# A change to a kernel

A Trainium2 kernel in raw Bass. Each change is traced through the code before it is run; then its result is given, and at the end why.

## The kernel

This version passes the check below. Parts that the changes do not touch are left out, as marked.

~~~python
import math
from contextlib import ExitStack
import numpy as np
import concourse.bass as bass
from concourse import mybir
P = 128
F = 96
CH = 4
TE = CH * P
RING = 4
GT = 7
GC = GT * P
EDGE_DIM = 4
MSG_EPS = 1e-7
EPS = 1e-5
BIG = 1e38
HC = 8
DST_BUFS = 5
LAST_ROUNDS = 3
PARTS = 3
AK = PARTS * PARTS * EDGE_DIM
# ... lines 22 to 44 left out
    def do(self, instruction):
        self.n += 1
        instruction.then_inc(self.semaphore, 1)
        self.eng.wait_ge(self.semaphore, self.base + self.n)
def build(nc, n_edges, x_in, chunk_last_in, node_rows_in, dst_cols_in, dst_before_in, dst_seq_in, src_cols_in, node_cols_in, next_row_in,
# ... lines 50 to 56 left out
    ET = edge_tiles(n_edges)
    EI = ET // RING
    EP = ET * TE
    NT = node_tiles(n_nodes)
    NG = NT // GT
    NP = NT * P
    FULL = n_nodes // P
    REST = n_nodes - FULL * P
    SEQ = EP // P
    CN = EP // P
    CB = math.ceil(CN / P)
    assert CN <= P * HC
# ... lines 69 to 71 left out
    assert n_nodes < NP and EXT == 2 and TE <= 2048 and JOBS == 51 and SLOTS == 4
    PARTS_F = PARTS * F
# ... lines 74 to 78 left out
    assert LATE > 0 and SCATTERS > EARLY
    FIRST_ROUNDS = 7
    ROWS_DONE = [1 + math.ceil((min((i + 1) * P * CH, SCATTERS) - EARLY) / BATCH) for i in range(EXT)]
    assert ROWS_DONE[-1] == BATCHES + 1
    ctx = ExitStack()
    with ctx:
        def sb(name, shape, t=f32):
            return ctx.enter_context(nc.sbuf_tensor(name, shape, t))
        def dram(name, shape, t=f32):
            return nc.dram_tensor(name, shape, t, kind="Internal").ap()
        def sem(name):
            return ctx.enter_context(nc.semaphore(name))
        def ring_sems(name):
            return [sem(f"{name}{s}") for s in range(RING)]
        def sems(suffix, names):
            return {n: sem(f"{n}_{suffix}") for n in names.split()}
# ... lines 95 to 97 left out
        rank_dram = dram("rank_dram", [EP], i8)
        attr_parts = dram("attr_parts", [PARTS * EDGE_DIM, EP], bf16)
        key_dram = dram("key_dram", [EP])
# ... lines 101 to 104 left out
        flag_dram = dram("flag_dram", [EP], i8)
        caps_dram = dram("caps_dram", [EP + 1], bf16)
        soft_sums_all = dram("soft_sums", [EP + 1, 2 * F])
        sums_all = dram("sums", [EP + 1, F])
        soft_sums, sums = soft_sums_all[0:EP, :], sums_all[0:EP, :]
# ... lines 110 to 112 left out
        caps_t = caps_dram[1:EP + 1].rearrange("(t e) -> t e", e=2 * TE)
# ... lines 114 to 124 left out
        x_sb = sb("x_sb", [P, NT, F])
        hidden = sb("hidden", [P, NP])
        h_sb = hidden[:, 0:NT * F].rearrange("p (k f) -> p k f", f=F)
        node_feat = hidden[0:F, :]
        z_sb = hidden[:, 0:NT * F].rearrange("p (k f) -> p k f", f=F)
# ... lines 130 to 140 left out
        assert 0 < FIRST_ENDS < NG and (NG - FIRST_ENDS) * GT * 2 * F <= RINGS_END
# ... lines 142 to 144 left out
        def parts_of(tensor):
            used = [0]
            def part(parts, width):
                used[0] += width
                assert used[0] <= tensor.shape[1], (used[0], tensor.shape)
                return tensor[0:parts, used[0] - width:used[0]]
            return part
# ... lines 152 to 165 left out
        parts_of_y = [t[:, 0:KB * PARTS_F // 2].bitcast(bf16).rearrange("p (b c f) -> p b c f", c=PARTS, f=F)
# ... lines 167 to 182 left out
        assert GC <= 2 * GT * F
# ... lines 184 to 187 left out
        attr_bf = [first(P, EP * EDGE_DIM // P // 2).bitcast(bf16) for _ in range(PARTS)]
        split = parts_of(second)
        attr_f, attr_rest = split(P, EP * EDGE_DIM // P), split(P, EP * EDGE_DIM // P)
        w_rest = sb("w_rest", [AK, F])
        w_part = [sb(f"w_part{i}", [AK, F], bf16) for i in range(PARTS)]
# ... lines 193 to 196 left out
        chunk_last, bits = setup(P, HC).bitcast(i32), setup(P, HC).bitcast(i32)
        last_lo, last_hi = setup(P, HC // 2).bitcast(bf16), setup(P, HC // 2).bitcast(bf16)
# ... lines 199 to 207 left out
        iota_lo = setup(P, P * HC // 2).bitcast(bf16).rearrange("p (n c) -> p n c", c=HC)
        iota_hi = setup(P, NT * HC // 2).bitcast(bf16).rearrange("p (n c) -> p n c", c=HC)
# ... lines 210 to 236 left out
        early_cols = slice(0, (CH - 1) * P)
        own_cols = slice((CH - 1) * P, CH * P)
# ... lines 239 to 243 left out
        hot_lo = setup(P, P * HC // 2).bitcast(bf16).rearrange("p (n c) -> p n c", c=HC)
        hot_hi = setup(P, NT * HC // 2).bitcast(bf16).rearrange("p (n c) -> p n c", c=HC)
# ... lines 246 to 259 left out
        w_conv = [sb(f"w_conv{i}", [F + 1, 2 * F]) for i in range(CONVS)]
        whole, mixed_in, moments = sb("whole", [P, 2, F]), sb("mixed_in", [P, 2, F]), sb("moments", [P, 2, 6])
        centre, root_of = sb("centre", [P, 2, 2]), sb("root_of", [P, 2])
        layer_out = sb("layer_out", [P, 2, F])
        turned_in = sb("turned_in", [F + 1, 2, P])
        floor_of, above = sb("floor_of", [F, 2, P]), sb("above", [F, 2, P])
        spare = sb("spare", [P, 2])
        rest1, rest2 = sb("rest1", [P, F]), sb("rest2", [P, F])
        packed = late
        pack_rest1, pack_rest2 = [packed(P, PACK * F).rearrange("p (k f) -> p k f", f=F) for _ in range(2)]
        pack_out = packed(P, 2 * PACK * F).rearrange("p (b k f) -> p b k f", b=2, f=F)
        turned_pack = hidden[0:F + 1, NT * F:NT * F + 2 * PACK * P].rearrange("p (b n) -> p b n", b=2)
        ps = ctx.enter_context(nc.psum_tensor("ps", [P, 8, 512], f32))
        def bank(b, parts=P, width=512):
# ... lines 274 to 279 stand in the diff
        weigh_ps = weigh_words.bitcast(bf16)
        def node_major(b):
            return ps[:, b:b + 2, :].rearrange("p b (k n) -> p (b k) n", n=P)
        def features_bank(g):
            return feature_major(6 * (g % 2))
        def feature_major(b):
            return ps[0:F, b:b + 2, :].rearrange("p b n -> p (b n)")[:, 0:GC]
        weights_landed, x_landed = sem("weights_landed"), sem("x_landed")
        cols_landed, seq_landed = sem("cols_landed"), sem("seq_landed")
        pool_step, consts_made = sem("pool_step"), sem("consts_made")
# ... lines 290 to 296 stand in the diff
        ranks_summed, ranks_made = sem("ranks_summed"), sem("ranks_made")
        starts_made = sem("starts_made")
        lasts_landed, lasts_ready, lasts_summed, chunk_found = (
            sem("lasts_landed"), sem("lasts_ready"), sem("lasts_summed"),
            sem("chunk_found"))
        rows_landed = [sem(f"rows_landed{h}") for h in range(math.ceil(NG / 2))]
        summed_up_to, shifted, deg_made, prefix_summed = (
            sem("summed_up_to"), sem("shifted"), sem("deg_made"), sem("prefix_summed"))
        index_made, relu_made = sem("index_made"), sem("relu_made")
        coefs_made, ef_bias_summed = sem("coefs_made"), sem("ef_bias_summed")
        diags_made, rows_spread = sem("diags_made"), sem("rows_spread")
        idx_landed = sem("idx_landed")
        flags_landed, attr_landed, ranks_landed = [
            [sem(f"{name}{h}") for h in range(RING // 2)]
# ... lines 311 to 314 left out
        ends_landed = [sem(f"ends_landed{b}") for b in range(2)]
        first_ends_stored = sem("first_ends_stored")
        dst_stored = [sem(f"dst_stored{b}") for b in range(2)]
        var_summed, rooted = sem("var_summed"), sem("rooted")
        coef_var_made, coef_rooted = sem("coef_var_made"), sem("coef_rooted")
        EDGE = "turned summed back copied"
        edge = [sems(f"e{p}", EDGE + {SOFT: " hid hrelu squared maxed scored parted expd weighed wrapped",
                                      MESSAGE: " hid hrelu squared relued placed counted"}[kind])
                for p, kind in enumerate(PASSES)]
        node = [sems(f"n{p}", "copied mixed normed kept taken"
                     + {SOFT: " prepared turned turned2 copied2 src_made src_kept dst_made dst_kept stored",
                        MESSAGE: " nh_made nh_kept nh_squared"}[kind])
                for p, kind in enumerate(PASSES)]
        cells_in_landed, cells_made, joint_cells_made = sem("cells_in_landed"), sem("cells_made"), sem("joint_cells_made")
        keys_turned, keys_kept, keys_stored = sem("keys_turned"), sem("keys_kept"), sem("keys_stored")
        keys_landed = [sem(f"keys_landed{h}") for h in range(RING // 2)]
        zeros_made, adj_cleared, marked, redirected, joint_ones_made = (
            sem("zeros_made"), sem("adj_cleared"), sem("marked"), sem("redirected"), sem("joint_ones_made"))
        adj_made = [sem(f"adj_made{s}") for s in range(RING)]
        constants_kept = sem("constants_kept")
        late_redirected = sem("late_redirected")
        late_made, adj_ready = [sem(f"late_made{b}") for b in range(2)], sem("adj_ready")
        joint_landed, links_landed, linked = sem("joint_landed"), sem("links_landed"), sem("linked")
        held = sem("held")
        elsewhere_made = sem("elsewhere_made")
        slot_landed = [sem(f"slot_landed{s}") for s in range(SLOTS)]
        out_landed = [sem(f"out_landed{b}") for b in range(2)]
# ... lines 342 to 369 left out
        def over_groups(eng, lead, lag, last=None, chain=None, steps=0, late=False):
# ... lines 371 to 375 left out
            with eng.Fori(1, NG - 1) as g:
# ... lines 377 to 384 left out
                assert not chain or chain.n == steps, chain.n
# ... lines 386 to 390 left out
        def over_jobs(step, eng, chain=None, steps=0, jobs=JOBS, head=EXT + 1 + SLOTS):
# ... lines 392 to 396 left out
            assert head + rounds * SLOTS == tail
            with eng.Fori(0, rounds) as u:
# ... lines 399 to 402 left out
                assert not chain or chain.n == SLOTS * steps, chain.n
# ... lines 404 to 407 left out
        def over_first_jobs(step, eng, between):
# ... lines 409 to 418 left out
            assert (tail - middle) % SLOTS == 0
# ... lines 420 to 442 left out
        def _(sp):
            sp.dma_start(chunk_last, chunk_last_in).then_inc(lasts_landed, 16)
            sp.dma_start(attr_f, attr_in.rearrange("(p j) -> p j", p=P)).then_inc(attr_in_landed, 16)
            sp.dma_start(x_sb[:, 0:FULL, :], x_in[0:FULL * P, :].rearrange("(k p) f -> p k f", p=P)).then_inc(x_landed, 16)
            sp.wait_ge(consts_made, 1)
            sp.dma_start(x_sb[0:REST, FULL, :], x_in[FULL * P:n_nodes, :]).then_inc(x_landed, 16)
            sp.dma_start(w_edge[:, :], w_edge_in).then_inc(attr_in_landed, 16)
            sp.dma_start(seq_now, dst_seq_in[1:1 + EP].rearrange("(p j) -> p j", p=P)).then_inc(seq_landed, 16)
            sp.dma_start(seq_before, dst_seq_in[0:EP].rearrange("(p j) -> p j", p=P)).then_inc(seq_landed, 16)
            sp.dma_start(seq_int, dst_cols_in).then_inc(cols_landed, 16)
            sp.dma_start(before_int, dst_before_in).then_inc(cols_landed, 16)
            sp.dma_start(src_cols, src_cols_in).then_inc(idx_landed, 16)
            sp.wait_ge(relu_made, 1)
            sp.dma_start(relu_table.rearrange("(k p) f -> p k f", p=P), hidden[:, 0:NT * F].rearrange(
                "p (k f) -> p k f", f=F)).then_inc(soft_stored, 16)
            for i in range(PARTS):
                sp.wait_ge(attr_cast, i + 1)
                sp.dma_start(attr_parts[i * EDGE_DIM:(i + 1) * EDGE_DIM, :].rearrange("a e -> (a e)").rearrange("(p j) -> p j", p=P),
                             attr_bf[i]).then_inc(soft_stored, 16)
            sp.wait_ge(w_split, 1)
# ... lines 463 to 469 stand in the diff
            sp.dma_start(flag_dram.rearrange("(p j) -> p j", p=P), flag8).then_inc(later_stored, 16)
            sp.dma_start(dst_table[NP:NP + P, :], s_row[:, :]).then_inc(later_stored, 16)
            sp.dma_start(soft_sums_all[EP:EP + 1, 0:F], ones[0:1, 0:F]).then_inc(later_stored, 16)
            sp.dma_start(soft_sums_all[EP:EP + 1, F:2 * F], s_row[0:1, :]).then_inc(later_stored, 16)
            sp.dma_start(sums_all[EP:EP + 1, :], s_row[0:1, :]).then_inc(later_stored, 16)
            sp.wait_ge(ranks_made, 1)
            for b in range(CB):
                m = min(P, CN - b * P)
                sp.dma_start(rank_dram[b * P * P:(b * P + m) * P].rearrange("(c e) -> c e", e=P), rank8[0:m, b, :])\
                  .then_inc(later_stored, 16)
            sp.wait_ge(soft_stored, 16 * SOFT_STORES)
            ranks_t = rank_dram.rearrange("(t e) -> t e", e=2 * TE)
            keys_t = key_dram.rearrange("(t e) -> t e", e=2 * TE)
            def clear(tile, h):
                sp.dma_start(adj_halves[bass.ds(tile, 1), :, h, :].rearrange("a p c -> (a p) c"), zeros)\
                  .then_inc(adj_cleared, 16)
            for p, kind in enumerate(PASSES):
# ... lines 487 to 489 left out
                def load(u, h):
# ... lines 491 to 498 left out
                    sp.dma_start(attr[:, s:s + 2, :].rearrange("p s e -> p (s e)"),
                                 attr_parts[:, bass.ds(t * TE, 2 * TE)].unsqueeze(0).to_broadcast([PARTS, PARTS * EDGE_DIM, 2 * TE]))\
                      .then_inc(attr_landed[h], 16)
                    if kind == MESSAGE:
                        wait(sp, e["counted"], t + 2 - RING)
                        sp.dma_start(keys[:, s:s + 2, :].rearrange("p s e -> p (s e)"),
                                     keys_t[one, :].to_broadcast([P, 2 * TE])).then_inc(keys_landed[h], 16)
                    if kind == SOFT:
                        wait(sp, e["maxed"], t + 2 - RING)
                        sp.dma_start(caps[:, s:s + 2, :].rearrange("p s e -> p (s e)"),
                                     caps_t[one, :].to_broadcast([F, 2 * TE])).then_inc(flags_landed[h], 16)
                        clear(u, h)
                    else:
                        wait(sp, e["summed"], t + 2 - RING)
                        sp.dma_start(flags[:, s:s + 2, :].rearrange("p s e -> p (s e)"),
                                     flag_t[one, :].to_broadcast([F, 2 * TE])).then_inc(flags_landed[h], 16)
                        wait(sp, e["turned"], t + 2 - RING)
                        sp.dma_start(ranks[:, s:s + 2, :].rearrange("p s e -> p (s e)"),
                                     ranks_t[one, :].to_broadcast([P, 2 * TE])).then_inc(ranks_landed[h], 16)
# ... lines 518 to 583 left out
                    joint = isinstance(j, int) and j < EXT
                    at = NT + j if joint else j - EXT
                    width = NT if joint else KB
                    tile = adj[at, :, 0:width * P] if isinstance(at, int) else \
                        adj[bass.ds(at, 1), :, :].rearrange("a p c -> (a p) c")
                    sp.dma_start(slots[:, lane, 0:width, :].rearrange("p b n -> p (b n)"), tile).then_inc(slot_landed[lane], 16)
                over_jobs(fill, sp)
            for b in range(2):
                sp.wait_ge(out_landed[b], 16 * len(range(b, NT, 2)))
        @block.gpsimd
        def _(pool):
            chain = Chain(pool, pool_step)
            nc.gpsimd.memset(x_sb[:, FULL:NT, :], 0.0).then_inc(consts_made, 1)
            def iota(t, pattern, step):
# ... lines 598 to 604 stand in the diff
            nc.gpsimd.memset(ones_bf[:, :], 1.0)
            nc.gpsimd.memset(s_row[:, :], 0.0)
            nc.gpsimd.memset(ident[:, :], 0.0)
            nc.gpsimd.memset(shift, 0.0)
            nc.gpsimd.memset(tri_bf[:, :], 1.0)
            chain.do(nc.gpsimd.memset(tri[:, :], 1.0))
            nc.gpsimd.affine_select(out=tri[:, :], in_=tri[:, :], compare_op=ALU.is_ge, fill=0.0, base=0,
                                    pattern=[[1, P]], channel_multiplier=-1)
            nc.gpsimd.affine_select(out=ident[:, :], in_=ident[:, :], compare_op=ALU.not_equal, fill=1.0, base=0,
                                    pattern=[[-1, P]], channel_multiplier=1)
            nc.gpsimd.affine_select(out=shift, in_=shift, compare_op=ALU.not_equal, fill=1.0, base=1,
                                    pattern=[[-1, P]], channel_multiplier=1)
            chain.do(nc.gpsimd.affine_select(out=tri_bf[:, :], in_=tri_bf[:, :], compare_op=ALU.is_ge, fill=0.0, base=0,
                                             pattern=[[1, P]], channel_multiplier=-1))
            nc.gpsimd.affine_select(out=shift, in_=shift, compare_op=ALU.not_equal, fill=1.0, base=1 - P,
                                    pattern=[[-1, P]], channel_multiplier=1)
            nc.gpsimd.memset(tri_bf[0:1, :], 0.0).then_inc(consts_made, 1)
# ... lines 622 to 627 left out
            iota(iota_p[:, :], [[0, 1]], 1)
            nc.gpsimd.iota(elsewhere[:, :, :], pattern=[[P * NOW, RING], [P, NOW]], base=CELLS, channel_multiplier=1)
            nc.gpsimd.iota(joint_row[:, :], pattern=[[1, ET]], base=NP, channel_multiplier=0,
                           allow_small_or_imprecise_dtypes=True)
            nc.gpsimd.iota(joint_block[:, :], pattern=[[1, EXT]], base=NT, channel_multiplier=0,
                           allow_small_or_imprecise_dtypes=True).then_inc(consts_made, 1)
            pool.wait_ge(chunk_found, 1)
# ... lines 635 to 640 left out
            for p, kind in enumerate(PASSES):
# ... lines 642 to 724 left out
                                in_=copies_late[:, c:c + 1], in_offset=None).then_inc(late_made[i % 2], 16)
                        if i:
                            batch_done(i - 1)
                    batch_done(BATCHES - 1)
                if kind == SOFT:
                    nc.gpsimd.iota(elsewhere_late[:, :], pattern=[[P, LATE]], base=CELLS + RING * NOW * P,
                                   channel_multiplier=1).then_inc(elsewhere_made, 1)
                    for g in range(NG):
                        pool.wait_ge(n["dst_kept"], g + 1)
                        wait_for_destinations(pool, g - 2)
                        for k in range(GT):
                            at = dst_row[:, g * GT + k:g * GT + k + 1]
                            pool.indirect_dma_start(out=dst_table, out_offset=bass.IndirectOffsetOnAxis(ap=at, axis=0),
                                                    in_=dst_bufs[g % DST_BUFS][:, k, :], in_offset=None)\
# ... lines 739 to 753 stand in the diff
                                 start=True, stop=True)
            for h in range(2):
                last = nc.tensor.matmul(bank(2 + h, 1, CN // 2), ones_bf[:, :], starts[:, h * CN // 2:(h + 1) * CN // 2],
                                        start=True, stop=True)
            last.then_inc(ranks_summed, 1)
            pe.wait_ge(summed_up_to, 1)
            nc.tensor.matmul(bank(7, P, NT), shift, up_to, start=True, stop=True).then_inc(shifted, 1)
            pe.wait_ge(deg_made, 1)
            pe.wait_ge(ranks_made, 1)
            nc.tensor.matmul(bank(3, P, NT), tri[:, :], has[:, :], start=True, stop=True)
            nc.tensor.matmul(bank(4, P, NT), ones[:, :], has[:, :], start=True, stop=True).then_inc(prefix_summed, 1)
            pe.wait_ge(soft_stored, 16 * SOFT_STORES)
            pe.wait_ge(weights_landed, 16 * WEIGHTS)
            for p, kind in enumerate(PASSES):
# ... lines 768 to 774 left out
                def turn(u, s):
# ... lines 776 to 778 left out
                    for c in range(CH):
                        last = nc.tensor.transpose(ps[0:F, s % 2, c * P:(c + 1) * P], src_rows[:, s, c, :], ident[:, :])
                    last.then_inc(e["turned"], 1)
                def score(u, s):
# ... lines 783 to 790 left out
                    for c in range(CH):
                        at = slice(c * P, (c + 1) * P)
                        nc.tensor.matmul(ps[0:F, s % 2, at], src_rows[:, s, c, :], ident[:, :], start=False, stop=False)
                        last = nc.tensor.matmul(ps[0:F, s % 2, at], dst_rows[:, s, c, :], rank_hot[:, s % 2, at],
                                                start=False, stop=c == CH - 1)
                    last.then_inc(e["turned"], 1)
                def turn_back(u, s):
# ... lines 798 to 800 left out
                    for r, b in ((sum_ring, 2), (num_ring, 3)) if kind == SOFT else ((sum_ring, 2 + s % 2),):
                        for c in range(CH):
                            last = nc.tensor.transpose(ps[:, b, c * F:(c + 1) * F],
# ... lines 804 to 872 left out
                if kind == SOFT:
# ... lines 874 to 887 left out
                    for b in range(CB):
                        m = min(P, CN - b * P)
                        last = nc.tensor.transpose(ps[0:m, 6 + b // 4, (b % 4) * P:(b % 4 + 1) * P],
# ... lines 891 to 925 left out
            for g in range(PACKS + 1):
                if g < PACKS:
                    pe.wait_ge(node[-1]["kept"], (pack_end(0, g) - 1) // GT + 1)
                    turn_pack(0, g, lambda k: x_sb[:, k, :])
# ... lines 930 to 954 left out
            def link_pack(g):
                wait(pe, conv["posted"], two_packs_back(0, g))
                for k in pack_tiles(g):
                    at = k % PACK * F
                    for e in range(EXT):
                        for c in range(PARTS):
                            last = nc.tensor.matmul(bank(g % 2)[:, at:at + F], links[:, k, e, :], y[:, NT + e, c, :],
                                                    start=e == 0 and c == 0, stop=e == EXT - 1 and c == PARTS - 1)
# ... lines 963 to 988 left out
                            turn_into(to, k, side, layer_out[:, side, :])
                        if follows and s == project_at:
                            project_into(to, k, side)
                        if first and q == 1:
                            wait_for_packs(1, s)
                        if first and q > 1 and s >= NT - 2:
                            pe.wait_ge(conv["split"], q * NT + s + 1)
                        if isinstance(j, int) and j == EXT and s >= NT:
                            pe.wait_ge(conv["extended"], q * EXT + s - NT + 1)
                        last = nc.tensor.matmul(bank(b, P, PARTS_F), slots[:, lane, s, :],
                                                y[:, s, :, :].rearrange("p c f -> p (c f)"), start=s == 0,
                                                stop=s == (NT if joint else KB) - 1)
                    last.then_inc(conv["summed_up"], 1)
                over_jobs(sum_up, pe)
# ... lines 1003 to 1011 stand in the diff
                act.dma_start(W[n][F:F + 1, :], rows_in[k:k + 1, :]).then_inc(weights_landed, 16)
            for k in range(CONVS):
                act.dma_start(w_conv[k][:, :], convs_in[k, :, :]).then_inc(weights_landed, 16)
            for k, n in enumerate(COLUMNS):
# ... lines 1016 to 1022 stand in the diff
                nc.scalar.activation(var[:, :], var[:, :], ACT.Sqrt, bias=eps[0:F, :]).then_inc(coef_rooted, 1)
            for p, kind in enumerate(PASSES):
                e, n = edge[p], node[p]
                if kind == MESSAGE:
                    coef_root(1)
                wait_for_tables(act, p)
                def valid_edges(u, s):
                    return max(0, min(TE, n_edges - (u * RING + s) * TE)) if isinstance(u, int) else TE
                def relu_and_stats(o, i, bias, total, squares, t, v, done, squared):
                    wait(act, squared, t)
                    if v < TE:
                        last = nc.scalar.activation(o[:, v:TE], i[:, v:TE], ACT.Relu, bias=bias)
                    if v:
                        last = nc.scalar.activation(o[:, 0:v], i[:, 0:v], ACT.Relu, bias=bias, accum_out=total[:, bass.ds(t, 1)])
# ... lines 1037 to 1043 left out
                def copy_back(u, s):
# ... lines 1045 to 1047 left out
                    if kind == SOFT:
                        if u == EI - LAST_ROUNDS and s == 0:
                            act.wait_ge(later_stored, 16 * LATER_STORES)
                        for half, b in ((0, 2), (1, 3)):
                            last = nc.scalar.activation(out_ring[:, s, :, half * F:(half + 1) * F],
                                                        bank(b, P, CH * F).rearrange("p (c f) -> p c f", f=F), ACT.Copy)
# ... lines 1054 to 1057 left out
                    else:
                        o = out_ring[:, s, 0:CH // 2, :].rearrange("p c f -> p (c f)")
                        nc.scalar.activation(o, bank(2 + s % 2, P, CH * F), ACT.Copy).then_inc(e["copied"], 1)
# ... lines 1061 to 1100 left out
                def keep(g):
                    act.wait_ge(n["normed"], g + 1)
                    nc.scalar.activation(of_group(x_sb, g), ng, ACT.Copy).then_inc(n["kept"], 1)
# ... lines 1104 to 1106 left out
                def copy_turned(g):
                    wait(act, n["mixed"], g)
                    act.wait_ge(n["turned"], g + 1)
                    nc.scalar.activation(fa[0:F, :], feature_major(0), ACT.Copy).then_inc(n["copied"], 1)
                def copy_result(g):
                    act.wait_ge(n["turned2"], g + 1)
                    nc.scalar.activation(node_feat[:, g * GC:(g + 1) * GC], feature_major(2), ACT.Copy).then_inc(n["copied2"], 1)
                def keep_sources(g):
                    act.wait_ge(n["src_made"], g + 1)
                    wait(act, n["stored"], g * 16)
                    nc.scalar.activation(xg, node_major(6)[:, 0:GT, 0:F], ACT.Copy).then_inc(n["src_kept"], 1)
                def keep_destinations(g):
                    act.wait_ge(n["dst_made"], g + 1)
                    wait_for_destinations(act, g - DST_BUFS)
                    nc.scalar.activation(dst_bufs[g % DST_BUFS], node_major(6)[:, 0:GT, 0:F], ACT.Copy).then_inc(n["dst_kept"], 1)
# ... lines 1122 to 1154 left out
            def evict_into(q, k, b):
                act.wait_ge(conv["turned"], k + (q * NT + 1))
                wait(act, conv["projected"], two_back(q * NT, k))
                nc.scalar.activation(turned_in[0:F, b, :], bank(2 + b, F, P), ACT.Relu if q == 1 else ACT.Copy)\
                  .then_inc(conv["evicted"], 1)
            def keep_z(q, k, b):
                act.wait_ge(conv["split"], k + (q * NT + 1))
                nc.scalar.activation(z_sb[:, bass.ds(k, 1), :].rearrange("p a f -> p (a f)"), bank(4 + b, P, 2 * F)[:, F:2 * F],
                                     ACT.Copy).then_inc(conv["zkept"], 1)
            def evict_pack(q, g):
# ... lines 1165 to 1167 left out
                nc.scalar.activation(turned_pack[0:F, g % 2, 0:n * P], bank(2 + g % 2, F, n * P),
                                     ACT.Relu if q == 1 else ACT.Copy).then_inc(conv["evicted"], n)
            def keep_z_pack(q, g):
                act.wait_ge(conv["split"], pack_end(q * NT, g))
                n = len(pack_tiles(g))
                nc.scalar.activation(z_sb[:, g * PACK:g * PACK + n, :], projected_pack(g % 2)[:, 0:n, F:2 * F], ACT.Copy)\
# ... lines 1174 to 1182 left out
            for q in range(1, CONVS):
                def follow(j, lane, nth):
# ... lines 1185 to 1198 left out
                    if q == 1:
                        nc.scalar.activation(x_sb[:, bass.ds(k, 1), :].rearrange("p a f -> p (a f)"), layer_out[:, b, :], ACT.Copy)\
# ... lines 1201 to 1210 left out
        def _(dve):
            v = nc.vector
            chain = Chain(dve, dve_step)
            def every(t, g):
                return of_group(t, g).unsqueeze(2).to_broadcast([P, GT, F])
            def by_feature(r):
                return r[:, :].unsqueeze(1).to_broadcast([P, GT, F])
            dve.wait_ge(lasts_landed, 16)
            chain.do(v.tensor_scalar(bits, chunk_last, 7, None, ALU.arith_shift_right))
            chain.do(v.tensor_copy(last_hi, bits))
            chain.do(v.tensor_scalar(bits, chunk_last, P - 1, None, ALU.bitwise_and))
            chain.do(v.tensor_copy(last_lo, bits))
            dve.wait_ge(consts_made, 2)
            v.tensor_tensor(hot_hi, last_hi.unsqueeze(1).to_broadcast([P, NT, HC]), iota_hi[:, :, :], ALU.is_equal)
            v.tensor_tensor(hot_lo, last_lo.unsqueeze(1).to_broadcast([P, P, HC]), iota_lo[:, :, :], ALU.is_equal)\
             .then_inc(lasts_ready, 1)
            dve.wait_ge(lasts_summed, 1)
            v.tensor_copy(counts, bank(0, P, NT)).then_inc(lasts_ready, 1)
            dve.wait_ge(lasts_summed, 2)
            chain.do(v.tensor_copy(total[:, :], bank(6, P, NT)))
            chain.do(v.tensor_tensor_scan(out=below[:, :], data0=total[:, :], data1=total[:, :], initial=0.0,
                                          op0=ALU.add, op1=ALU.bypass))
            chain.do(v.tensor_tensor(below[:, :], below[:, :], total[:, :], ALU.subtract))
# ... lines 1234 to 1246 stand in the diff
            v.tensor_scalar(cap16, flag8, 2.0 * BIG, -BIG, ALU.mult, ALU.add).then_inc(flag_made, 1)
            for t in (ef_sum, ef_sq, mg_sum, mg_sq):
                v.memset(t[:, :], 0.0)
            dve.wait_ge(attr_in_landed, 32)
            chain.do(v.tensor_copy(w_part[0][:, :], w_edge[:, :]))
            chain.do(v.tensor_tensor(w_rest[:, :], w_edge[:, :], w_part[0][:, :], ALU.subtract))
            chain.do(v.tensor_copy(w_part[1][:, :], w_rest[:, :]))
            chain.do(v.tensor_tensor(w_rest[:, :], w_rest[:, :], w_part[1][:, :], ALU.subtract))
            v.tensor_copy(w_part[2][:, :], w_rest[:, :]).then_inc(w_split, 1)
            dve.wait_ge(cols_landed, 32)
            v.tensor_tensor(starts[:, :], seq_int, before_int, ALU.not_equal).then_inc(starts_made, 1)
            dve.wait_ge(ranks_summed, 1)
            for b in range(CB):
                m = min(P, CN - b * P)
                v.tensor_copy(rank8[0:m, b, :], ps[0:m, 4 + b // 4, (b % 4) * P:(b % 4 + 1) * P])
# ... lines 1262 to 1264 left out
            chain.do(v.tensor_tensor_scan(out=now, data0=started, data1=started, initial=0.0, op0=ALU.add, op1=ALU.bypass))
            chain.do(v.tensor_tensor(now, now, started, ALU.subtract))
            chain.do(v.tensor_tensor(now, now, starts[0:1, :], ALU.add))
            chain.do(v.tensor_scalar(now, now, -1.0, None, ALU.add))
            v.tensor_copy(first_rank[:, :], now).then_inc(ranks_made, 1)
            for g in range(NG):
                rows, at = (search_rows[0], g) if g < HALF_GROUPS else (search_rows[1], g - HALF_GROUPS)
                dve.wait_ge(rows_landed[g // 2], 16 * GT * min(2, NG - g // 2 * 2))
                chain.do(v.tensor_tensor(is_in, rows[:, at * GT:(at + 1) * GT, :],
                                         of_group(node_number, g).unsqueeze(2).to_broadcast([P, GT, P]), ALU.is_le))
                chain.do(v.reduce_sum(of_group(within, g), is_in, axis=X))
            v.scalar_tensor_tensor(up_to, chunk_f, float(P), within, ALU.mult, ALU.add).then_inc(summed_up_to, 1)
            dve.wait_ge(summed_up_to, 1)
            chain.do(v.tensor_scalar(end_f[:, :], up_to, -1.0, 0.0, ALU.add, ALU.max))
            dve.wait_ge(shifted, 1)
            chain.do(v.tensor_tensor(deg[:, :], up_to, bank(7, P, NT), ALU.subtract))
            v.tensor_copy(deg[0:1, 0:1], up_to[0:1, 0:1])
            chain.do(v.tensor_tensor(deg[0:1, 1:NT], up_to[0:1, 1:NT], bank(7, 1, NT - 1), ALU.subtract))
            chain.do(v.tensor_scalar(tile_ready[:, :], bank(7, 1, NT), float(EARLY * P), float(BATCH * P - 1 - EARLY * P),
                                     ALU.max, ALU.add))
            chain.do(v.tensor_scalar(tile_ready[:, :], tile_ready[:, :], (BATCH * P).bit_length() - 1, None,
                                     ALU.logical_shift_right))
            chain.do(v.tensor_scalar(tile_ready[:, :], tile_ready[:, :], 1.0, float(BATCHES + 1), ALU.add, ALU.min))
            chain.do(v.tensor_scalar(group_stored[:, :], bank(7, 1, NT)[:, GT - 1:NT:GT], 1.0, float(RING * TE - 1),
                                     ALU.max, ALU.add))
# ... lines 1290 to 1302 left out
            chain.do(v.scalar_tensor_tensor(end_row[:, :], end_row[:, :], float(-EP), has[:, :], ALU.add, ALU.mult))
            chain.do(v.tensor_scalar(end_row[:, :], end_row[:, :], float(EP), None, ALU.add))
            dve.wait_ge(prefix_summed, 1)
            chain.do(v.tensor_copy(total[:, :], bank(4, P, NT)))
            chain.do(v.tensor_tensor_scan(out=below[:, :], data0=total[:, :], data1=total[:, :], initial=0.0,
                                          op0=ALU.add, op1=ALU.bypass))
            chain.do(v.tensor_copy(all_with[:, :], below[:, NT - 1:NT]))
            chain.do(v.tensor_tensor(below[:, :], below[:, :], total[:, :], ALU.subtract))
            chain.do(v.tensor_tensor(end_f[:, :], below[:, :], bank(3, P, NT), ALU.add))
            chain.do(v.tensor_tensor(end_f[:, :], end_f[:, :], has[:, :], ALU.subtract))
            chain.do(v.tensor_tensor(others[:, :], node_number[:, :], end_f[:, :], ALU.subtract))
            chain.do(v.tensor_scalar(others[:, :], others[:, :], all_with[:, :], None, ALU.add))
            chain.do(v.tensor_tensor(end_f[:, :], end_f[:, :], others[:, :], ALU.subtract))
            chain.do(v.tensor_tensor(end_f[:, :], end_f[:, :], has[:, :], ALU.mult))
            chain.do(v.tensor_tensor(end_f[:, :], end_f[:, :], others[:, :], ALU.add))
# ... lines 1318 to 1324 stand in the diff
                w0, w1 = node_f, goes_on
                low, row = node_f.bitcast(i32), goes_on.bitcast(i32)
                by_tile = lambda t: t.rearrange("p (t c) -> p t c", c=CH)
                spread = lambda t: t.unsqueeze(2).to_broadcast([P, ET, CH])
                chain.do(v.tensor_copy(w0, node_cols))
                chain.do(v.tensor_tensor(by_tile(w1), by_tile(w0), spread(next_row[:, :]), ALU.is_equal))
                gap = node_cols.bitcast(f32)
                chain.do(v.tensor_tensor(by_tile(gap), spread(joint_row[:, :]), by_tile(w0), ALU.subtract))
                chain.do(v.tensor_tensor(w1, w1, gap, ALU.mult))
                chain.do(v.tensor_tensor(row, w0, w1, ALU.add))
                chain.do(v.tensor_scalar(low, row, P - 1, None, ALU.bitwise_and))
                chain.do(v.tensor_scalar(node_cols, row, 7, None, ALU.logical_shift_right))
                chain.do(v.tensor_scalar(key[:, :], src_cols, P - 1, None, ALU.bitwise_and))
                chain.do(v.tensor_scalar(src_block, src_cols, 7, None, ALU.logical_shift_right))
                chain.do(v.scalar_tensor_tensor(w1, node_cols, float(P), key[:, :], ALU.mult, ALU.add))
                chain.do(v.scalar_tensor_tensor(node_cols, w1, float(KB), src_block, ALU.mult, ALU.add))
# ... lines 1341 to 1344 left out
                chain.do(v.scalar_tensor_tensor(joint_at[:, :], joint_tile[:, :], float(P), iota_p[:, :].to_broadcast([P, EXT]),
                                                ALU.mult, ALU.add))
                chain.do(v.scalar_tensor_tensor(joint_tile[:, :], joint_at[:, :], float(KB), joint_block[:, :], ALU.mult, ALU.add))
# ... lines 1348 to 1350 left out
                for b in range(0, CB, 4):
                    n = min(4, CB - b)
                    whole_blocks = n if (b + n) * P <= CN else n - 1
                    chain.do(v.tensor_copy(key_rows[:, b:b + whole_blocks, :].rearrange("p b n -> p (b n)"),
                                           ps[:, 6 + b // 4, 0:whole_blocks * P]))
                m = CN - (CB - 1) * P
                v.tensor_copy(key_rows[0:m, CB - 1, :], ps[0:m, 6 + (CB - 1) // 4, (CB - 1) % 4 * P:((CB - 1) % 4 + 1) * P])\
                 .then_inc(keys_kept, 1)
            def norm_coefs(number, total, squares, count, g, beta, s, t):
# ... lines 1360 to 1363 left out
                chain.do(v.scalar_tensor_tensor(var[:, :], var[:, :], 1.0 / count, tmp[:, :], ALU.mult, ALU.subtract))
# ... lines 1365 to 1369 left out
                chain.do(v.tensor_tensor(t[:, :], beta[:, :], tmp[:, :], ALU.subtract))
            for p, kind in enumerate(PASSES):
                e, n = edge[p], node[p]
                if kind == MESSAGE:
# ... lines 1374 to 1377 left out
                    v.tensor_tensor(msg_bias[:, :], bank(2, F, 1), col["b_msg"][:, :], ALU.add).then_inc(coefs_made, 1)
                    v.tensor_copy(bank(ROW_NUMBERS), iota_p[:, :].to_broadcast([P, TE])).then_inc(constants_kept, 1)
# ... lines 1380 to 1425 left out
                def scan(u, s):
# ... lines 1427 to 1431 left out
                    v.tensor_tensor_scan(out=slot(sum_ring, s), data0=flags[:, s, :],
                                         data1=bank(s % 2, F),
                                         initial=last_of(sum_ring, s), op0=ALU.mult, op1=ALU.add).then_inc(e["summed"], 1)
                def running_max(u, s):
# ... lines 1436 to 1445 left out
                    v.tensor_tensor(weight[:, b, :], bank(b, F), last_max[:, s * TE:(s + 1) * TE], ALU.subtract)\
                     .then_inc(e["scored"], 1)
                def soft_scan(u, s):
# ... lines 1449 to 1453 left out
                    v.tensor_tensor_scan(out=slot(sum_ring, s), data0=bank(DECAY_BANK + b, F), data1=weight[:, b, :],
                                         initial=last_of(sum_ring, s), op0=ALU.mult, op1=ALU.add)
                    dve.wait_ge(e["weighed"], t + 1)
                    v.tensor_tensor_scan(out=slot(num_ring, s), data0=bank(DECAY_BANK + b, F), data1=weighted[:, b, :],
                                         initial=last_of(num_ring, s), op0=ALU.mult, op1=ALU.add).then_inc(e["summed"], 1)
# ... lines 1459 to 1491 left out
                def layer_norm(g):
                    chain.do(v.reduce_sum(mean[:, :], res, axis=X))
                    chain.do(v.tensor_scalar(mean[:, :], mean[:, :], 1.0 / F, None, ALU.mult))
                    chain.do(v.tensor_tensor(res, res, mean[:, :].unsqueeze(2).to_broadcast([P, GT, F]), ALU.subtract))
# ... lines 1496 to 1500 left out
                    v.tensor_tensor(ng, res, rstd[:, :].unsqueeze(2).to_broadcast([P, GT, F]), ALU.mult)\
                     .then_inc(n["normed"], 1)
                def soft_prepare(g):
# ... lines 1504 to 1508 left out
                    v.tensor_tensor(grp, num_g, of_group(x_sb, g), ALU.add).then_inc(n["prepared"], 1)
                def add_and_norm(g):
                    dve.wait_ge(n["mixed"], g + 1)
                    wait(dve, n["normed"], g)
                    v.tensor_tensor(res, mixed, of_group(x_sb, g), ALU.add).then_inc(n["taken"], 1)
                    dve.wait_ge(n["taken"], g + 1)
                    layer_norm(g)
                def join(g):
# ... lines 1517 to 1520 left out
                    chain.do(v.tensor_tensor(res, res, sq, ALU.add))
                    chain.do(v.tensor_tensor(res, res, of_group(x_sb, g), ALU.add))
                    dve.wait_ge(n["mixed"], g + 1)
                    v.tensor_tensor(res, res, mixed, ALU.add).then_inc(n["taken"], 1)
# ... lines 1525 to 1536 left out
            def split(source, y, done, count):
                first, second_part, third = [y[:, c, :] for c in range(PARTS)]
                chain.do(v.tensor_copy(first, source))
                chain.do(v.tensor_tensor(rest1[:, :], source, first, ALU.subtract))
                chain.do(v.tensor_copy(second_part, rest1[:, :]))
                chain.do(v.tensor_tensor(rest2[:, :], rest1[:, :], second_part, ALU.subtract))
# ... lines 1543 to 1548 left out
            def split_pack(q, g):
# ... lines 1550 to 1552 left out
                first, second_part, third = [parts_of_y[q % 2][:, g * PACK:g * PACK + n, c, :] for c in range(PARTS)]
                chain.do(v.tensor_copy(first, source))
                chain.do(v.tensor_tensor(left1, source, first, ALU.subtract))
                chain.do(v.tensor_copy(second_part, left1))
                chain.do(v.tensor_tensor(left2, left1, second_part, ALU.subtract))
# ... lines 1558 to 1561 left out
            def reduce_job(j, lane, b):
                dve.wait_ge(conv["summed_up"], j + 1)
                v.tensor_reduce(whole[:, b, :], bank(lane % 2, P, PARTS_F).rearrange("p (c f) -> p f c", f=F), axis=X,
                                op=ALU.add).then_inc(conv["reduced"], 1)
                dve.wait_ge(conv["reduced"], j + 1)
            z_of = lambda k: z_sb[:, bass.ds(k, 1), :].rearrange("p a f -> p (a f)")
            def hold(j, lane, nth):
                b = lane % 2
                reduce_job(j, lane, b)
                v.scalar_tensor_tensor(z_of(j), whole[:, b, :], rdeg[:, bass.ds(j, 1)], z_of(j), ALU.mult, ALU.add)\
                 .then_inc(held, 1)
            dve.wait_ge(conv["zkept"], NT)
            def extend(i):
                dve.wait_ge(linked, i + 1)
                dve.wait_ge(held, NT if i else SLOTS + 1 + FIRST_ROUNDS * SLOTS)
                chain.do(v.tensor_reduce(whole[:, i % 2, :], bank(6 + i, P, PARTS_F).rearrange("p (c f) -> p f c", f=F), axis=X,
                                         op=ALU.add))
# ... lines 1579 to 1583 left out
            def post_pack(g):
# ... lines 1585 to 1587 left out
                tiles, result = slice(g * PACK, g * PACK + n), pack_out[:, g % 2, 0:n, :]
                chain.do(v.tensor_tensor(result, bank(g % 2, P, n * F).rearrange("p (k f) -> p k f", f=F),
                                         rdeg[:, tiles].unsqueeze(2).to_broadcast([P, n, F]), ALU.mult))
                v.tensor_tensor(result, result, z_sb[:, tiles, :], ALU.add).then_inc(conv["posted"], n)
# ... lines 1592 to 1596 left out
            for q in range(1, CONVS):
                def finish(j, lane, nth):
# ... lines 1599 to 1601 left out
                    v.tensor_reduce(whole[:, b, :], acc, axis=X, op=ALU.add).then_inc(conv["reduced"], 1)
# ... lines 1603 to 1618 left out
                    joining = v.scalar_tensor_tensor(to, whole[:, b, :], rdeg[:, bass.ds(k, 1)], flat(z_sb), ALU.mult, ALU.add)
                    if q % 2:
                        chain.do(joining)
                        chain.do(v.tensor_tensor(mixed_in[:, b, :], mixed_in[:, b, :], flat(x_sb), ALU.add))
# ... lines 1623 to 1627 left out
                        v.tensor_scalar(layer_out[:, b, :], mixed_in[:, b, :], centre[:, b, 0:1], root_of[:, b:b + 1],
                                        ALU.subtract, ALU.mult).then_inc(conv["posted"], 1)
# ... lines 1630 to 1633 left out
                    if q == 2:
# ... lines 1635 to 1639 left out
                        v.scalar_tensor_tensor(turned_in[0:F, b, :], floor_of[:, b, :], -1.0, above[:, b, :], ALU.add, ALU.add)\
# ... lines 1641 to 1644 left out
def kernel(**inputs):
# ... lines 1646 to 1661 left out
    chunk_last = np.full((P * HC,), -1, a["dst"].dtype)
# ... lines 1663 to 1666 left out
    arrays = {
        "x_dram": a["x"],
        "chunk_last_dram": np.ascontiguousarray(chunk_last.reshape(HC, P).T),
# ... lines 1670 to 1677 left out
        "attr_dram": np.ascontiguousarray(np.concatenate(
            [a["edge_attr_4"], np.zeros((ep - n_edges, EDGE_DIM), a["edge_attr_4"].dtype)]).T).reshape(-1),
        "w_edge_dram": np.tile(a["L1_gnn_W_edge"], (PARTS * PARTS, 1)),
# ... lines 1681 to 1690 left out
~~~

## The check

Each version is built for the chip and then run in the instruction-level simulator with its race detector on. The run must end, and the outputs must be finite and agree with the reference within bounds. A version can fail by a data race, a semaphore race, a deadlock, NaN or inf, wrong values, a read of memory that it has not written, or a refusal by the build. The simulator fills memory that was never written with NaN and refuses most reads of bytes that still belong to an earlier tile.

## Change 1, to the kernel above

~~~diff
--- before.py
+++ after.py
@@ -274,6 +274,12 @@
             return ps[0:parts, b, 0:width]
         def projected_pack(b):
             return ps[:, 4 + 2 * b:6 + 2 * b, :].rearrange("p b (k n) -> p (b k) n", n=2 * P)
+        eps_ps = bank(7)[:, 511:512]
+        CUT, PER_ROW = 4 * 512, EP * EDGE_DIM // P
+        cuts = [slice(0, CUT), slice(CUT, PER_ROW)]
+        assert CUT < PER_ROW <= 7 * 512
+        def attr_cut(h):
+            return ps[:, 0:7, :].rearrange("p b n -> p (b n)")[:, cuts[h]]
         DECAY_BANK = 4
         ROW_NUMBERS, WEIGHTS_BANK = 4, 5
         weigh_words = bank(WEIGHTS_BANK, P, (TE + (CH - 1) * P) // 2)
@@ -290,7 +296,7 @@
         dve_step = sem("dve_step")
         flag_made = sem("flag_made")
         attr_in_landed, w_split = sem("attr_in_landed"), sem("w_split")
-        attr_cast, attr_left = sem("attr_cast"), sem("attr_left")
+        attr_cast, attr_left, attr_cut_made = sem("attr_cast"), sem("attr_left"), sem("attr_cut_made")
         soft_stored, later_stored = sem("soft_stored"), sem("later_stored")
         WEIGHTS = len(MATRICES) + len(BIAS) + CONVS + len(COLUMNS)
         SOFT_STORES, LATER_STORES = 3 + 2 * PARTS, 5 + CB + RING * LAST_ROUNDS
@@ -463,7 +469,7 @@
             for j in range(PARTS):
                 rows = slice(j * PARTS * EDGE_DIM, (j + 1) * PARTS * EDGE_DIM)
                 sp.dma_start(w_edge_parts[rows, :], w_part[j][rows, :]).then_inc(soft_stored, 16)
-            sp.wait_ge(consts_made, 2)
+            sp.wait_ge(consts_made, 3)
             sp.wait_ge(flag_made, 2)
             sp.dma_start(caps_dram[0:EP].rearrange("(p j) -> p j", p=P), cap16).then_inc(soft_stored, 16)
             sp.dma_start(caps_dram[EP:EP + 1].rearrange("(p j) -> p j", p=1), ones_bf[0:1, 0:1]).then_inc(soft_stored, 16)
@@ -598,7 +604,7 @@
                 return nc.gpsimd.iota(t, pattern=pattern, base=0, channel_multiplier=step,
                                       allow_small_or_imprecise_dtypes=True)
             iota(iota_lo[:, :, :], [[1, P], [0, HC]], 0)
-            iota(iota_hi[:, :, :], [[1, NT], [0, HC]], 0)
+            iota(iota_hi[:, :, :], [[1, NT], [0, HC]], 0).then_inc(consts_made, 1)
             iota(node_number[:, :], [[P, NT]], 1)
             nc.gpsimd.memset(ones[:, :], 1.0)
             nc.gpsimd.memset(eps[:, :], EPS)
@@ -739,15 +745,16 @@
                                 .then_inc(dst_stored[g % 2], 16)
         @block.tensor
         def _(pe):
-            pe.wait_ge(consts_made, 2)
             pe.wait_ge(lasts_ready, 1)
             for c in range(HC):
                 last = nc.tensor.matmul(bank(0, P, NT), hot_lo[:, :, c], hot_hi[:, :, c], start=c == 0, stop=c == HC - 1)
             last.then_inc(lasts_summed, 1)
+            pe.wait_ge(consts_made, 3)
             pe.wait_ge(lasts_ready, 2)
             nc.tensor.matmul(bank(1, P, NT), tri[:, :], counts, start=True, stop=True)
             nc.tensor.matmul(bank(6, P, NT), ones[:, :], counts, start=True, stop=True).then_inc(lasts_summed, 1)
             pe.wait_ge(starts_made, 1)
+            pe.wait_ge(attr_left, 2)
             for b in range(CB):
                 m = min(P, CN - b * P)
                 nc.tensor.matmul(ps[0:m, 4 + b // 4, (b % 4) * P:(b % 4 + 1) * P], starts[:, b * P:b * P + m], tri_bf[:, :],
@@ -1003,9 +1010,14 @@
         @block.scalar
         def _(act):
             act.wait_ge(attr_in_landed, 32)
+            act.wait_ge(chunk_found, 1)
             for i, left in enumerate((attr_f, attr_rest, attr_rest)):
                 wait(act, attr_left, i)
                 nc.scalar.activation(attr_bf[i], left, ACT.Copy).then_inc(attr_cast, 1)
+                act.wait_ge(attr_cast, i + 1)
+                if i + 1 < PARTS:
+                    for h, part in enumerate(cuts):
+                        nc.scalar.activation(attr_cut(h), attr_bf[i][:, part], ACT.Copy).then_inc(attr_cut_made, 1)
             for k, n in enumerate(MATRICES):
                 act.dma_start(W[n][0:F, :], matrices_in[k, :, :]).then_inc(weights_landed, 16)
             for n, k in BIAS.items():
@@ -1016,7 +1028,7 @@
                 act.dma_start(col[n][:, :], columns_in[k, :, :]).then_inc(weights_landed, 16)
             act.dma_start(next_row[:, :], next_row_in.to_broadcast([P, ET])).then_inc(cells_in_landed, 16)
             act.dma_start(next_cols[:, :], next_cols_in).then_inc(cells_in_landed, 16)
-            act.wait_ge(consts_made, 2)
+            act.wait_ge(consts_made, 3)
             act.wait_ge(weights_landed, 16 * WEIGHTS)
             def coef_root(number):
                 act.wait_ge(coef_var_made, number)
@@ -1234,13 +1246,18 @@
             chain.do(v.tensor_tensor(chunk_f, below[:, :], bank(1, P, NT), ALU.add))
             chain.do(v.tensor_scalar(chunk_f, chunk_f, float(CN - 1), None, ALU.min))
             v.tensor_copy(chunk_i, chunk_f).then_inc(chunk_found, 1)
-            dve.wait_ge(attr_cast, 1)
-            v.tensor_tensor(attr_rest, attr_f, attr_bf[0], ALU.subtract).then_inc(attr_left, 1)
+            chain.do(v.memset(eps_ps, MSG_EPS))
+            dve.wait_ge(attr_cut_made, 2)
+            v.tensor_tensor(attr_rest[:, cuts[0]], attr_f[:, cuts[0]], attr_cut(0), ALU.subtract)
+            v.tensor_tensor(attr_rest[:, cuts[1]], attr_f[:, cuts[1]], attr_cut(1), ALU.subtract).then_inc(attr_left, 1)
             dve.wait_ge(x_landed, 32)
-            v.tensor_scalar(h_sb, x_sb[:, :, :], 0.0, MSG_EPS, ALU.max, ALU.add).then_inc(relu_made, 1)
-            dve.wait_ge(attr_cast, 2)
+            v.scalar_tensor_tensor(hidden[:, 0:NT * F], x_sb[:, :, :].rearrange("p k f -> p (k f)"), 0.0,
+                                   eps_ps.to_broadcast([P, NT * F]), ALU.max, ALU.add)\
+             .then_inc(relu_made, 1)
+            dve.wait_ge(attr_cut_made, 4)
             dve.wait_ge(attr_left, 1)
-            v.tensor_tensor(attr_rest, attr_rest, attr_bf[1], ALU.subtract).then_inc(attr_left, 1)
+            v.tensor_tensor(attr_rest[:, cuts[0]], attr_rest[:, cuts[0]], attr_cut(0), ALU.subtract)
+            v.tensor_tensor(attr_rest[:, cuts[1]], attr_rest[:, cuts[1]], attr_cut(1), ALU.subtract).then_inc(attr_left, 1)
             dve.wait_ge(seq_landed, 32)
             v.tensor_tensor(flag8, seq_now, seq_before, ALU.is_equal).then_inc(flag_made, 1)
             dve.wait_ge(flag_made, 1)
@@ -1318,7 +1335,7 @@
             v.tensor_copy(dst_row[:, :], end_f[:, :]).then_inc(index_made, 1)
             dve.wait_ge(index_made, 1)
             dve.wait_ge(soft_stored, 16 * SOFT_STORES)
-            dve.wait_ge(consts_made, 3)
+            dve.wait_ge(consts_made, 4)
             def cells_of_edges():
                 dve.wait_ge(cells_in_landed, 16 * 3)
                 dve.wait_ge(idx_landed, 16)
~~~

### Trace

1. The diff in order.
   - PSUM names: `eps_ps` is column 511 of bank 7. `attr_cut(h)` views banks 0 to 6, split by `cuts` at column 2048.
   - Semaphores: `attr_cut_made` is new.
   - SP: the wait before the caps stores goes from `consts_made` 2 to 3.
   - Pool: `iota_hi` now increments `consts_made`.
   - PE: the first constants wait moves below the bank 0 matmuls and becomes 3. `pe.wait_ge(attr_left, 2)` is added before the rank matmuls.
   - ACT: it waits for `chunk_found`, waits for its own `attr_cast`, and copies parts 0 and 1 into PSUM. Its later constants wait becomes 3.
   - DVE: it sets `eps_ps`, subtracts the PSUM copies in two pieces per round, and makes the relu with `scalar_tensor_tensor`. Its late wait goes from 3 to 4.

2. Sizes. `JOBS == 51` with `EXT == 2` suggests NT = 49, so NT * F = 4704. The assertion `CUT < PER_ROW <= 7 * 512` bounds PER_ROW between 2049 and 3584. PER_ROW is 16 * ET, so a value such as ET = 196 gives 3136, CN = 784 and CB = 7. Cut 0 then fills banks 0 to 3 (2048 fp32), and cut 1 fills banks 4, 5 and part of 6. The upper bound keeps every cut out of bank 7. If the assertion failed, the build would stop; EP comes from an input size that is not printed, but CN <= P * HC and the SBUF shapes are consistent with it.

3. `consts_made` counts. Pool order is the `x_sb` memset (1), `iota_hi` (2), the `tri_bf` row memset (3), `joint_block` (4). SP still waits 1 for the `x_sb` memset. DVE's unchanged `wait_ge(consts_made, 2)` now ends at `iota_hi`. Does DVE read a later constant behind it? `hot_hi` and `hot_lo` read only `iota_hi` and `iota_lo`, and `iota_lo` is issued earlier. The Trainium skill gives GpSimd's queue strict FIFO order per core and joins all eight cores at an instruction's completion, so each core has finished its `iota_lo` share before `iota_hi` signals. Later DVE work stands behind `lasts_summed` 2, which PE posts only after `consts_made` 3. The value 2 cannot come from another increment, since one engine raises the semaphore in order.

4. PE's moved wait. The bank 0 matmuls read `hot_lo` and `hot_hi`, covered by `lasts_ready` 1. The next two read `tri`, `ones` and `counts`; the wait for 3 and `lasts_ready` 2 stand in front of them. `ones_bf` and `tri_bf` come later still. No constant loses its guard here.

5. ACT against the older users of banks 0 to 6. PE has written banks 0, 1 and 6; DVE reads bank 0 into `counts`, bank 6 into `total`, bank 1 into `chunk_f`. Could ACT overwrite one early? `act.wait_ge(chunk_found, 1)` is met by `v.tensor_copy(chunk_i, chunk_f).then_inc(chunk_found, 1)`, and the bank 1 read precedes it through `chain.do`. All three reads are finished, and PE cannot proceed past `attr_left` 2.

6. Round 0 by hand. ACT copies `attr_f` to `attr_bf[0]`, raises `attr_cast` to 1 and waits for it, so the read of `attr_bf[0]` sees finished bytes. Two copies raise `attr_cut_made` to 1 and 2. DVE waits for 2, so both banks ranges are written; it subtracts cut 0, then cut 1, and raises `attr_left` to 1 on the second. `attr_f` is visible to DVE through ACT's `attr_in_landed` 32, the full count of both DMAs.

7. Round 1. ACT waits for `attr_left` 1 before reading `attr_rest`, and before rewriting banks 0 to 6. DVE's read of cut 0 has only the increment of the following instruction. The skill states that VectorE's queue is strict FIFO, and the two are on that one engine, so the second's completion covers the first. DVE meanwhile reads bank 7 in the relu, a different bank from ACT's writes. ACT raises the count to 4. DVE waits for 4 before changing `attr_rest`; ACT's read of `attr_rest` is complete then, because `act.wait_ge(attr_cast, 2)` precedes the cut copies.

8. Round 2 and PE. ACT waits for `attr_left` 2, fills `attr_bf[2]` and writes no PSUM, as `i + 1 < PARTS` is false. PE, behind `attr_left` 2, writes banks 4 and 5 for ranks and 2 and 3 for sums. DVE's cut reads are done by then and ACT's last cut write is older. No bank is touched by two engines.

9. `eps_ps`. `chain.do(v.memset(eps_ps, MSG_EPS))` writes and waits. PE first writes bank 7 behind `summed_up_to` 1, posted by DVE far after the relu. Every one of 128 partitions is set. The relu computes max(x, 0) + 1e-7, the old formula, over the contiguous 4704 columns that `h_sb` views. It has one PSUM tensor input, which is the limit the skill gives for VectorE; the other is SBUF, both fp32, step 0 on a read. The cut subtractions also have one PSUM input each.

10. ACT's PSUM writes are fp32, a 4-byte dtype as required, 2048 elements at most against ScalarE's 4K free dimension for PSUM. They span banks. The skill's one-bank limit is for matmul output, and it notes multi-bank reads; some doubt stays for ScalarE writes. The fp32 copy of a bf16 value is exact, so the differences equal those from `attr_bf` directly.

11. Cycle hunt. `chunk_found` needs `lasts_landed`, Pool constants and PE, none behind ACT. DVE then needs ACT, which needs `w_edge` landed; SP issues it after `consts_made` 1. SP stops at `relu_made`, but `x`, `seq` and `cols` loads are issued earlier. PE's `attr_left` 2 comes from DVE before `starts_made`, so it adds no new dependence. DVE's `ranks_summed` wait follows both. No cycle appears.

12. Remaining waits. SP and ACT at 3 still mean the `tri_bf` row memset; DVE at 4 still means `joint_block`. The Chain class and any count it holds are partly left out; the printed assertions concern loop chains only.

13. Weighing. No step found a fault. The riskiest access is ACT's second rewrite of banks 0 to 6, closed by `wait(act, attr_left, i)` at i = 1, and PE's return to banks 2 to 5, closed by `pe.wait_ge(attr_left, 2)`. Residual doubt lies in the multi-bank ScalarE write. The forecast is a pass.

Verdict before the run: it passes the check (chance of passing: 86 in 100).

### Result

The version passed the check. It also gave the right result on a Trainium2 chip.

## Why change 1 passed

A near version failed with a data race:

~~~text
PsumBankConflict: PSUM bank conflict (core 0): Activation WRITE(ps) and the earlier DVE WRITE(ps) both use PSUM bank 3, partitions 0-31, and nothing orders them: the earlier instruction is DVE instruction #14 and engine Activation is only synchronized with DVE instructions through #13.
Prior Instruction I-36061 : DVE Memset out=[dt.float32@ps_set+2047:[[4096, 128], [1, 1]]] mode=Const constant=869711765  update:S[dve_step]++1
Current Instruction I-29208 : ACT Activation wait:S[attr_cast]>=1 out=[dt.float32@ps_set:[[4096, 128], [1, 1568]]] in=[dt.bfloat16@area_set+7840:[[26112, 128], [1, 1568]], 0, 1, 0] func=ActivationFunctionType.Copy  update:S[attr_cut_made]++1
~~~

From that version to this one:

~~~diff
--- before.py
+++ after.py
@@ -275,9 +275,10 @@
         def projected_pack(b):
             return ps[:, 4 + 2 * b:6 + 2 * b, :].rearrange("p b (k n) -> p (b k) n", n=2 * P)
-        eps_ps = bank(3)[:, 511:512]
-        CUT = EP * EDGE_DIM // P // 2
-        cuts = [slice(h * CUT, (h + 1) * CUT) for h in range(2)]
+        eps_ps = bank(7)[:, 511:512]
+        CUT, PER_ROW = 4 * 512, EP * EDGE_DIM // P
+        cuts = [slice(0, CUT), slice(CUT, PER_ROW)]
+        assert CUT < PER_ROW <= 7 * 512
         def attr_cut(h):
-            return ps[:, 4 * h:4 * h + 4, :].rearrange("p b n -> p (b n)")[:, 0:CUT]
+            return ps[:, 0:7, :].rearrange("p b n -> p (b n)")[:, cuts[h]]
         DECAY_BANK = 4
         ROW_NUMBERS, WEIGHTS_BANK = 4, 5
~~~

The easiest place to break is `eps_ps`. DVE raises `chunk_found` and only then issues `chain.do(v.memset(eps_ps, MSG_EPS))`, while ACT starts its PSUM copies once `act.wait_ge(chunk_found, 1)` and its own `attr_cast` wait are met. Nothing orders that memset with ACT's first fill, or the relu's later read of `eps_ps` with ACT's second fill. They are safe only because they use different banks.

`eps_ps = bank(7)[:, 511:512]` with `ps[:, 0:7, :]` and `assert CUT < PER_ROW <= 7 * 512` keeps that true. In the near version the constant sat at `bank(3)[:, 511:512]`, element 2047. Its cut 0 had 1568 columns, so it reached columns 1536 to 1567, in bank 3. The message names DVE #14, the memset, with Activation synchronized only through #13. The bytes are disjoint, yet the bank is shared; the Trainium skill's PSUM page states that rule too.

Two cuts of 1568 make 3136 columns per row: now cut 0 fills banks 0 to 3 and cut 1 fills banks 4, 5 and 64 columns of bank 6.

Reuse of banks 0 to 6 is ordered: `chunk_found` follows DVE's reads, `wait(act, attr_left, i)` guards the second fill, and `pe.wait_ge(attr_left, 2)` guards PE's return.

The trace in hindsight. Steps 2 and 7 decided it, by keeping the cuts out of bank 7 and seeing the relu read there beside ACT's writes. The trace never named the memset after `chunk_found` as unordered with ACT, and step 13 ranked the ordered reuse of banks as riskiest.

Step 3: "`hot_hi` and `hot_lo` read only `iota_hi` and `iota_lo`" is false; they also read `last_hi` and `last_lo`, finished by `chain.do`.

Step 8: "No bank is touched by two engines" is false; ACT, DVE and PE all use banks 2 to 5, in an order that the semaphores fix.

Step 2 guessed 3136; the near message's 1568 confirms it. Step 12 rested on left-out Chain lines. The result settles step 10's doubt about ScalarE writes spanning banks.

To carry over. When a constant is parked in PSUM after the increment that releases another engine, compare its bank, not its bytes, with every bank that engine then reads or writes.
